# A change to a kernel

A Trainium2 kernel in raw Bass. Each change is traced through the code before it is run; then its result is given, and at the end why.

## The inputs

The reference program's inputs, by name, type and shape:

~~~text
x: float32 [4, 512, 288]
cond_1152: float32 [4, 288]
L0_cond_P: float32 [288, 64]
L0_cond_W: float32 [2016, 288]
L0_cond_b: float32 [2016]
L1_cond_W_qkv: float32 [288, 864]
L1_cond_b_qkv: float32 [864]
L1_cond_W_proj: float32 [288, 288]
L1_cond_b_proj: float32 [288]
L1_cond_W_fc1: float32 [288, 1152]
L1_cond_b_fc1: float32 [1152]
L1_cond_W_fc2: float32 [1152, 288]
L1_cond_b_fc2: float32 [288]
L1_cond_W_ada: float32 [288, 1728]
L1_cond_b_ada: float32 [1728]
L2_cond_w_qkv: float32 [288, 864]
L2_cond_b_qkv: float32 [864]
L2_cond_w_proj: float32 [288, 288]
L2_cond_b_proj: float32 [288]
L2_cond_qn_g: float32 [18]
L2_cond_qn_b: float32 [18]
L2_cond_kn_g: float32 [18]
L2_cond_kn_b: float32 [18]
L2_cond_w1: float32 [288, 1152]
L2_cond_b1: float32 [1152]
L2_cond_w2: float32 [1152, 288]
L2_cond_b2: float32 [288]
L2_cond_w_ada: float32 [288, 1728]
L2_cond_b_ada: float32 [1728]
L3_cond_w_adaln: float32 [288, 1728]
L3_cond_b_adaln: float32 [1728]
L3_cond_w_qkv: float32 [288, 864]
L3_cond_b_qkv: float32 [864]
L3_cond_w_proj: float32 [288, 288]
L3_cond_b_proj: float32 [288]
L3_cond_w_gate: float32 [288, 4]
L3_cond_w1: float32 [4, 288, 1152]
L3_cond_b1: float32 [4, 1152]
L3_cond_w2: float32 [4, 1152, 288]
L3_cond_b2: float32 [4, 288]
~~~

## The kernel

This version passes the check below. Parts that the changes do not touch are left out, as marked.

~~~python
from contextlib import ExitStack
import numpy as np
import concourse.bass as bass
from concourse import mybir
F32 = mybir.dt.float32
F32R = mybir.dt.float32r
ALU = mybir.AluOpType
ACT = mybir.ActivationFunctionType
AX = mybir.AxisListType.X
B, N, C = 4, 512, 288
H, HD = 16, 18
FF = 4 * C
D = 64
LAYERS = 3
EXPERTS = (1, 1, 4)
TT = N // 128
FT = FF // 128
NM = 3
MROWS = (126, 126, 36)
SCALE = float(HD) ** -0.5
LN_EPS, QK_EPS = 1e-6, 1e-5
VW = HD + 1
ORDER = [7 * m + j for j in range(7) for m in range(NM) if 7 * m + j < H]
START = [ORDER.index(j) for j in range(7)]
WIDTH = [len([m for m in range(NM) if 7 * m + j < H]) for j in range(7)]
# ... lines 26 to 29 left out
STEPS = 4 * B
SQUARINGS, DEGREE = 14, 6
ROUNDS = DEGREE - 1 + SQUARINGS
EBASE = [sum(EXPERTS[:l]) for l in range(LAYERS + 1)]
BANK = ("ln", "q", "k", "v", "qtok", "ktok", "max", "proj")
PLAIN = (
    [(2, "ln", 1, 2), (4, "q", 1, 0), (5, "q", 1, 1), (6, "q", 1, 2), (7, "k", 1, 0)],
    [(0, "k", 1, 1), (3, "k", 1, 2), (4, "proj", -1, 0), (6, "proj", -1, 1)],
    [(0, "proj", -1, 2), (2, "proj", -1, 3), (4, "v", 1, 0), (6, "v", 1, 1)] + [(4 + t, "stats", 2, t) for t in range(TT)],
    [(0, "v", 1, 2), (0, "mean", 2, 0), (2, "v", 1, 3), (2, "scale", 2, 0), (3, "scale", 2, 1), (4, "ln", 2, 0),
     (6, "ln", 2, 1)])
NORMED = (
    [(1, "kvar", 1, 1), (3, "ktok", 1, 2), (4, "q", 1, 0), (5, "kvar", 1, 2), (5, "ktok", 1, 3), (5, "q", 1, 1),
     (6, "q", 1, 2), (6, "proj", -1, 0), (7, "kvar", 1, 3), (7, "proj", -1, 1)],
    [(t, "stats", 2, t) for t in range(TT)] +
    [(0, "proj", -1, 2), (1, "k", 1, 0), (3, "k", 1, 1), (4, "k", 1, 2), (4, "proj", -1, 3), (4, "mean", 2, 0),
     (5, "v", 1, 0), (5, "v", 1, 1), (5, "scale", 2, 0), (6, "v", 1, 2), (6, "v", 1, 3), (6, "scale", 2, 1),
     (7, "ln", 2, 0)],
    [(0, "ln", 2, 1), (3, "ln", 2, 2), (4, "qtok", 2, 0), (5, "qvar", 2, 0), (6, "qtok", 2, 1), (7, "qvar", 2, 1)],
    [(0, "qtok", 2, 2), (2, "qvar", 2, 2), (3, "qtok", 2, 3), (5, "qvar", 2, 3), (5, "ktok", 2, 0), (7, "kvar", 2, 0),
     (7, "ktok", 2, 1)])
def plan(layer, s):
    b, g = divmod(s, 4)
# ... lines 53 to 71 stand in the diff
            if (kind, t) != ("k", 1):
                out.append((at, kind + "var", 1, t))
    return sorted(out, key=lambda x: x[0])
EPILOGUE = [("out", STEPS - 1, k) for k in range(4)] + [("proj", B - 1, t) for t in range(TT)]
def all_order(layer):
    seq = prologue(layer) + [x[1:] for x in warm_up(layer)]
    for s in range(STEPS):
        seq += [x[1:] for x in plan(layer, s)]
    return seq + EPILOGUE
def misc_order(layer):
    return [key for key in all_order(layer) if key[0] in BANK]
def norm_plan(layer, b, f):
    if f == 1 and EXPERTS[layer] > 1:
        return [("gate", b, 0)]
    if f >= 6 and b + 1 < B:
        return [("ln", b + 1, f - 6)]
    return []
def norm_order(layer):
    seq = [("ln", 0, c) for c in range(3)]
    for b in range(B):
        for f_ in range(FT):
            seq += norm_plan(layer, b, f_)
    return seq
def number(orders):
    out, n = [], 0
    for seq in orders:
        out.append({key: n + i for i, key in enumerate(seq)})
        n += len(seq)
    return out
def build(nc, a, out):
    with ExitStack() as ctx:
        def sb(name, shape, dt=F32, where=ctx):
            return where.enter_context(nc.sbuf_tensor(name, shape, dt))
        ps = ctx.enter_context(nc.psum_tensor("ps", [128, 8, 512], F32))
        gate_rows = nc.dram_tensor("gate_rows", (LAYERS, B, 2, C), F32).ap()
        X = sb("X", [128, B * TT, C])
        ident = sb("ident", [128, 128])
        ada = sb("ada", [128, LAYERS, 3, 4, B])
        stats = sb("stats", [128, TT, 6])
# ... lines 111 to 127 left out
        WA = sb("WA", [128, LAYERS, 3, 6 * C], F32, p0)
        bacol = sb("bacol", [128, LAYERS, 3, 4], F32, p0)
        barow = sb("barow", [B, LAYERS, 2, C], F32, p0)
        grow = sb("grow", [B, LAYERS, 2, C], F32, p0)
# ... lines 132 to 150 left out
        Q3 = sb("Q3", [100, H, N], F32R, pa)
        mrow = Q3[96:100, 0, :]
        K3 = sb("K3", [96, H, N], F32R, pa)
        stage = sb("stage", [126, 2, 2, NM, N], F32R, pa)
        Pr = sb("Pr", [128, 2, 4, N], F32, pa)
        V = sb("V", [128, 2, TT, 320], F32, pa)
        HQ = sb("HQ", [128, 5, N], F32R, pa)
        WQ = sb("WQ", [128, 5, 3 * C], F32R, pa)
# ... lines 159 to 164 left out
        qkcol = sb("qkcol", [126, 2, NM, 2], F32, pa)
# ... lines 166 to 172 left out
        RawQ = Pr[:, :, :, :].rearrange("p a h n -> p (a h n)")[:, 0:9 * C].rearrange("p (s n) -> p s n", s=3)
# ... lines 174 to 197 left out
        ada_in = [sem(f"ada_in{l}") for l in range(LAYERS)]
# ... lines 199 to 232 left out
        wq_in = sem("wq_in")
        wq_split = sem("wq_split")
        wp_in = sem("wp_in")
        gate_in = sem("gate_in")
# ... lines 237 to 239 left out
        misc_full = sem("misc_full")
        misc_free = sem("misc_free")
# ... lines 242 to 252 left out
        staged = sem("staged")
# ... lines 254 to 259 left out
        att_zero = sem("att_zero")
# ... lines 261 to 270 left out
        norm_full = sem("norm_full")
# ... lines 272 to 278 left out
        qk_in = [sem(f"qk_in{j}") for j in range(7)]
        MISC = number([misc_order(l) for l in range(LAYERS)])
        NORM = number([norm_order(l) for l in range(LAYERS)])
        held = []
        for l in range(LAYERS):
# ... lines 284 to 289 stand in the diff
            return steps[0]
        pool_steps = [0]
        def pool_step():
            pool_steps[0] += 1
            return pool_steps[0]
# ... lines 295 to 298 left out
        def parts(dst, c):
            if c < 2:
                return dst[:, c, :], dst[:, 2 + c, :], slice(0, 128)
            return dst[0:96, 4, :], dst[32:64, 4, :], slice(32, 64)
        def low_of(eng, kind, i, k, h):
            if kind == "ln":
                hi, lo, rows = parts(HQ, k)
                high = hi if k < 2 else HQ[32:64, 4, :]
                return eng.tensor_tensor(lo, act32[rows, h % 2, :], high.bitcast(F32), ALU.subtract)
# ... lines 308 to 313 stand in the diff
        @block.sync
        def _(sp):
            sp.dma_start(Psb[:, 0:2, :], a["P"][0:256, :].rearrange("(s p) d -> p s d", p=128)).then_inc(p_in, 16)
            sp.dma_start(Psb[0:32, 2, :], a["P"][256:C, :]).then_inc(p_in, 16)
            sp.dma_start(T[:, :], a["P"][0:D, :]).then_inc(p_in, 16)
# ... lines 319 to 326 left out
            for l in range(LAYERS):
# ... lines 328 to 330 left out
            sp.wait_ge(ada_ev, 5 * LAYERS)
            for l in range(LAYERS):
                sp.dma_start(gate_rows[l], grow[:, l, :, :]).then_inc(gate_out, 16)
            sp.wait_ge(gate_out, 16 * LAYERS)
            phase_end(sp)
            def load3(dst, src, landed):
                sp.dma_start(dst[:, 0:2, :], src[0:256, :].rearrange("(s p) n -> p s n", p=128)).then_inc(landed, 16)
                for r in range(3):
                    sp.dma_start(dst[32 * r:32 * r + 32, 2, :], src[256:C, :]).then_inc(landed, 16)
            def wide(src):
                return src.broadcast_to([128, C])
            for l in range(LAYERS):
                phase_begin(sp, 2 * l + 1)
                load3(RawQ, a["w_qkv"][l], wq_in)
                sp.dma_start(WP[:, :, :], a["w_proj"][l]).then_inc(wp_in, 16)
                sp.dma_start(qkcol[:, :, :, :], a["qkcol"][l]).then_inc(wp_in, 16)
                sp.dma_start(vrow[:, :], wide(a["vrow"][l:l + 1])).then_inc(wp_in, 16)
                sp.dma_start(prow[:, :], wide(a["prow"][l:l + 1])).then_inc(wp_in, 16)
                for i in range(2):
                    sp.dma_start(qkrow[:, i, :], wide(a["qkrow"][l, i:i + 1])).then_inc(wp_in, 16)
# ... lines 351 to 361 stand in the diff
                                stage[HD * j:HD * j + HD, qk, part, 0:WIDTH[j], :].bitcast(F32)).then_inc(qk_in[j], 16)
                def place_max(s):
                    sp.wait_ge(misc_free, MISC[l]["max", s, 0] + 1)
# ... lines 365 to 372 stand in the diff
                    b, g = divmod(s, 4)
                    if g == 0 and b > 0:
                        place(b, 5)
                        place(b, 6)
                    if s + 1 < STEPS:
                        place_max(s + 1)
                    if b + 1 < B:
                        if g == 1:
                            sp.wait_ge(staged, 6 * (4 * l + b + 2))
                            place(b + 1, 0)
                        if g == 2:
                            place(b + 1, 1)
                            place(b + 1, 2)
                        if g == 3:
                            place(b + 1, 3)
                            place(b + 1, 4)
                phase_end(sp)
                phase_begin(sp, 2 * l + 2)
                E = EXPERTS[l]
# ... lines 392 to 413 left out
            phase_begin(sp, 2 * LAYERS + 1)
# ... lines 415 to 425 left out
        def _(pool):
# ... lines 427 to 445 left out
            def norm_root(i):
                pool.wait_ge(var_ready, i + 1)
                pool.tensor_scalar(var4[:, :], mv[:, :, 1], LN_EPS, None, ALU.add).then_inc(pool_done, 1)
                pool.wait_ge(pool_done, pool_step())
                pool.tensor_tensor(rstd[:, :], var4[:, :], neghalf[:, 0:TT], ALU.pow).then_inc(rstd_ready, 1)
                pool.wait_ge(rstd_ready, i + 1)
# ... lines 452 to 467 left out
            def head_roots(qk, b, t):
# ... lines 469 to 475 left out
                    return
                pool.tensor_tensor(r, v, neghalf[:, :], ALU.pow).then_inc(pool_done, 1)
                pool.wait_ge(pool_done, pool_step())
                x = heads_of(qk)[:, t, :].rearrange("p (h e) -> p h e", e=HD)
                pool.tensor_tensor(x, x, per_head(r), ALU.mult).then_inc(qn_ready, 1)
# ... lines 481 to 487 stand in the diff
                pool.wait_ge(pool_done, pool_step())
                pool.memset(V[:, :, :, :], 1.0).then_inc(att_zero, 1)
# ... lines 490 to 496 stand in the diff
                            pool.wait_ge(act_split, 3 * (4 * l + b) + k + 1)
                        else:
                            pool.wait_ge(staged, 6 * (4 * l + b) + 3 * "qk".index(kind) + k + 1)
                    if kind in ("qtok", "ktok") and b > 0:
                        center("qk".index(kind[0]), b, k)
                    if kind in ("qvar", "kvar"):
                        head_roots("qk".index(kind[0]), b, k)
# ... lines 504 to 510 stand in the diff
                        pool.wait_ge(norm_free, NORM[l]["ln", b, c] + 1)
# ... lines 512 to 517 stand in the diff
            dve.memset(ps[0:D, 6, 0:B * D], 0.0).then_inc(skew_zero, 1)
            dve.wait_ge(p_in, 96)
            dve.wait_ge(consts, 5)
            dve.wait_ge(silu_exp, 1)
            dve.tensor_scalar(cexp[:, :, :], cexp[:, :, :], 1.0, None, ALU.add).then_inc(dve_done, 1)
            dve.wait_ge(dve_done, step())
# ... lines 524 to 580 left out
            def ada_add(l):
                dve.wait_ge(ada_mm, l + 1)
                dve.wait_ge(ada_b_in, 16 * (1 + LAYERS))
                n = 8 * B
                for rows, lo, hi in ((128, 0, 2), (96, 2, 3)):
                    dve.tensor_tensor(
                        ada[0:rows, l, lo:hi, :, :].rearrange("p c v b -> p (c v) b"),
                        ps[0:rows, 4, 4 * B * lo:4 * B * hi].rearrange("p (x b) -> p x b", b=B),
                        bacol[0:rows, l, lo:hi, :].rearrange("p c v -> p (c v)").unsqueeze(2).broadcast_to(
                            [rows, 4 * (hi - lo), B]), ALU.add).then_inc(ada_ev, 1)
                dve.wait_ge(ada_ev, 5 * l + 2)
                for rows, lo, hi in ((128, 0, 2), (96, 2, 3)):
                    for c in range(lo, hi):
                        x = ada[0:rows, l, c, 1::2, :]
                        ins = dve.tensor_scalar(x, x, 1.0, None, ALU.add)
                ins.then_inc(ada_ev, 1)
                for i, bank in ((0, 5), (1, 7)):
                    dve.tensor_tensor(grow[:, l, i, :], ps[0:B, bank, 0:C], barow[:, l, i, :], ALU.add).then_inc(ada_ev, 1)
            for j in range(D):
# ... lines 600 to 602 left out
                for at, kind, *args in BACKGROUND:
                    if kind == "turn" and j == at:
                        skew_add()
                    if kind == "turn" and j == at + 1:
                        skew_scale()
                    if kind == "ada" and at == j - 1:
# ... lines 609 to 625 left out
            def norm_stats(b, t):
                dve.bn_stats(stats[:, t, :], X[:, TT * b + t, :]).then_inc(dve_done, 1)
                step()
            def norm_mean():
                dve.wait_ge(dve_done, steps[0])
                for t in range(TT):
                    dve.bn_aggr(mv[:, t, :], stats[:, t, :]).then_inc(dve_done, 1)
                    step()
                dve.wait_ge(dve_done, steps[0])
                dve.tensor_copy(rowt0[:, 0:TT], mv[:, :, 0]).then_inc(var_ready, 1)
            def norm_scale(i, b, tiles):
                dve.wait_ge(rstd_ready, i + 1)
                for t in tiles:
                    dve.tensor_scalar(xn[:, t, 0:C], X[:, TT * b + t, :], mv[:, t, 0:1], rstd[:, t:t + 1],
                                      ALU.subtract, ALU.mult).then_inc(dve_done, 1)
                    step()
                dve.wait_ge(dve_done, steps[0])
                for r in range(2):
                    dve.tensor_copy(xn[:, tiles[0]:tiles[-1] + 1, C + 32 * r:C + 32 * r + 32],
                                    xn[:, tiles[0]:tiles[-1] + 1, C - 32:C]).then_inc(xn_ready, 1)
            def norm(i, b, free):
                for t in range(TT):
                    norm_stats(b, t)
                norm_mean()
                free()
                norm_scale(i, b, (0, 1))
                norm_scale(i, b, (2, 3))
            def split_weights(dst, src, c):
                if c < 2:
                    dve.tensor_copy(dst[:, c, :], src[:, :]).then_inc(dve_done, 1)
                    dve.wait_ge(dve_done, step())
                    return dve.tensor_tensor(dst[:, 2 + c, :], src[:, :], dst[:, c, :].bitcast(F32), ALU.subtract)
                dve.tensor_copy(dst[0:96, 4, :], src[0:96, :]).then_inc(dve_done, 1)
                dve.wait_ge(dve_done, step())
                return dve.tensor_tensor(dst[64:96, 4, :], src[64:96, :], dst[64:96, 4, :].bitcast(F32), ALU.subtract)
            for l in range(LAYERS):
                M, W = MISC[l], NORM[l]
# ... lines 663 to 665 left out
                def work(kind, i, k):
                    if kind == "max":
                        return
                    if kind == "stats":
                        norm_stats(i, k)
                        return
                    if kind == "mean":
                        norm_mean()
                        return
                    if kind == "scale":
                        if i > 0 and k == 0:
                            dve.wait_ge(misc_full, M["ln", i - 1, 2] + 1)
                        norm_scale(8 * l + i, i, (2 * k, 2 * k + 1))
                        return
                    if kind == "out":
                        if k == 0:
                            dve.wait_ge(av_done, 4 * (STEPS * l + i + 1))
                            if i > 0:
                                dve.wait_ge(ot_ready, STEPS * l + i)
                            dve.transpose(oTok[:, :, :].rearrange("p c e -> p (c e)"), ps[:, 6, :]).then_inc(o_out, 1)
                        elif k == 1:
                            dve.wait_ge(o_out, STEPS * l + i + 1)
                            dve.reciprocal(rsum[:, :], oTok[:, :, HD]).then_inc(o_rec, 1)
                        elif k == 2:
                            dve.wait_ge(o_rec, STEPS * l + i + 1)
                            dve.tensor_tensor(oTok[:, :, :], oTok[:, :, :],
                                              rsum[:, :].unsqueeze(2).broadcast_to([128, 16, 32]), ALU.mult).then_inc(o_mul, 1)
                        else:
                            dve.wait_ge(o_mul, STEPS * l + i + 1)
                            if i >= 5:
                                dve.wait_ge(misc_full, M["proj", (i - 5) // 4, TT - 1] + 1)
                            dve.transpose(oT[:, i % 5, :], oTok[:, :, :].rearrange("p c e -> p (c e)")).then_inc(ot_ready, 1)
                        return
                    if kind in ("qvar", "kvar"):
                        qk = "qk".index(kind[0])
# ... lines 701 to 716 left out
                        dve.tensor_reduce(qstat[:, 2, k, :], sq, AX, ALU.add).then_inc(qk_var, 1)
                        if i == 0:
                            for w in ([v - 1] if k > 0 else []) + ([v] if k == TT - 1 else []):
                                dve.wait_ge(qk_root, w + 1)
                                y = heads_of(qk)[:, w % TT, :].rearrange("p (h e) -> p h e", e=HD)
# ... lines 722 to 735 stand in the diff
                                dve.wait_ge(att_zero, 2 * (l + 1))
                            if i >= 2:
                                dve.wait_ge(av_done, 4 * (STEPS * l + 4 * (i - 1)))
                        dve.tensor_tensor(
                            V[:, i % 2, k, 0:H * VW].rearrange("p (h e) -> p h e", e=VW)[:, :, 0:HD],
                            bank[:, 0:C].rearrange("p (h e) -> p h e", e=HD),
                            vrow[:, :].rearrange("p (h e) -> p h e", e=HD), ALU.add).then_inc(misc_free, 1)
                    elif kind == "proj":
                        x = ptmp[:, :]
                        dve.wait_ge(dve_done, steps[0])
                        dve.tensor_tensor(x, bank[:, 0:C], prow[:, :], ALU.add).then_inc(misc_free, 1)
                        dve.wait_ge(misc_free, n + 1)
# ... lines 748 to 751 left out
                    elif kind in ("qtok", "ktok"):
                        qk = "qk".index(kind[0])
                        t = heads_of(qk)[:, k, :]
                        if k == 0 and i > 0:
                            dve.wait_ge(misc_full, M["qk"[qk], i - 1, NM - 1] + 1)
                        dve.tensor_tensor(t, bank[:, 0:C], qkrow[:, qk, :], ALU.add).then_inc(misc_free, 1)
                        dve.wait_ge(misc_free, n + 1)
                        dve.tensor_reduce(qstat[:, 0, k, :], t.rearrange("p (h e) -> p h e", e=HD),
                                          AX, ALU.add).then_inc(qk_sum, 1)
                def negmax_unit(s, i):
                    n = 16 * (STEPS * l + s) + i
                    if i == 0 and s >= 2:
                        dve.wait_ge(misc_full, M["max", s - 2, 0] + 1)
                    dve.wait_ge(a_full, n + 1)
                    dve.tensor_reduce(negmax[:, s % 2, i % 4, i // 4:i // 4 + 1], ps[:, 3 + n % 3, :],
# ... lines 767 to 779 stand in the diff
                            work(*key)
                    negmax_unit(i // 16, i % 16)
                for s in range(STEPS):
                    for u in range(8):
                        for at, *key in plan(l, s):
                            if at == u:
                                work(*key)
                        if s + 2 < STEPS:
                            negmax_unit(s + 2, 2 * u)
                            negmax_unit(s + 2, 2 * u + 1)
                for key in EPILOGUE:
                    work(*key)
                dve.wait_ge(dve_done, steps[0])
                phase_end(dve)
                phase_begin(dve, 2 * l + 2)
# ... lines 795 to 801 stand in the diff
                    k = (EBASE[l] + e) % 2
                    dve.wait_ge(w_raw[n % 2], raw_total(n))
                    src = raw[:, n % 2, :]
                    if e > 0:
                        dve.wait_ge(acc_full, 4 * B * (EBASE[l] + e - 1)) if e > 1 or l > 0 else None
# ... lines 807 to 824 left out
                def split_hidden(n):
                    dve.wait_ge(f_free, n + 1)
                    if n >= 3:
                        U, ft = divmod(n - 3, FT)
                        if ft < FT - 1:
                            dve.wait_ge(g_used, (FT - 1) * U + ft + 1)
# ... lines 831 to 854 left out
                def choose(b):
                    dve.wait_ge(norm_full, W["gate", b, 0] + 1)
                    dve.tensor_copy(lg[:, :, :], ps[:, 7, 0:4 * TT].rearrange("p (t e) -> p t e", e=4)).then_inc(norm_free, 1)
                    dve.wait_ge(norm_free, W["gate", b, 0] + 1)
# ... lines 859 to 867 left out
                    def w(i, j):
                        p = pairs.index((i, j))
# ... lines 870 to 893 left out
                def weigh(b):
                    dve.wait_ge(cw_exp, b + 1)
                    dve.tensor_tensor(tmp4[:, 1, :, :], tmp4[:, 1, :, :], chosen[:, :, :], ALU.mult).then_inc(dve_done, 1)
                    dve.wait_ge(dve_done, step())
                    dve.tensor_reduce(top[:, 0, :], tmp4[:, 1, :, :], AX, ALU.add).then_inc(dve_done, 1)
                    dve.wait_ge(dve_done, step())
                    dve.reciprocal(top[:, 1, :], top[:, 0, :]).then_inc(dve_done, 1)
                    dve.wait_ge(dve_done, step())
# ... lines 902 to 908 stand in the diff
                    piece(0, q)
                dve.wait_ge(wg_in, wg_in_total(l))
                if E > 1:
                    for c in range(3):
                        split_weights(Wg, rawg[:, c, :], c).then_inc(wg_split, 1)
                units = [(e, b) for e in range(E) for b in range(B)]
                for v, (e, b) in enumerate(units):
                    U = B * EBASE[l] + v
                    for ft in range(FT):
                        if e == 0:
                            if ft == 4 and b + 1 < B:
                                mlp_norm(b + 1)
                            for kind, i, c in norm_plan(l, b, ft):
                                if kind == "gate":
# ... lines 923 to 928 stand in the diff
                        if e + 1 < E and b > 0 and ft in (3, 6):
                            piece(e + 1, 2 * (b - 1) + (ft == 6))
                finish(B * EBASE[l] + len(units) - 1, *units[-1])
                phase_end(dve)
        @block.scalar
        def _(act):
            act.wait_ge(p_in, 96)
            act.activation(cexp[:, :, :], ccol[:, :, :], ACT.Exp, scale=-1.0).then_inc(silu_exp, 1)
            def xt_copy(b, c):
                n = 3 * b + c
                rows = 128 if c < 2 else 32
# ... lines 940 to 942 left out
                act.activation(XT[0:rows, c, :], ps[0:rows, 4, :], ACT.Copy).then_inc(xt_ev, 1)
# ... lines 944 to 946 left out
            def exp_copy(r):
                act.wait_ge(exp_mm, 2 * r + 2)
                k = 1.0 / (DEGREE - 1 - r) if r < DEGREE - 1 else 1.0
                act.activation(EF[:, (r + 1) % 2].rearrange("p x b j -> p (x b j)"), ps[0:D, 6, :],
                                               ACT.Copy, scale=k).then_inc(exp_ev, 1)
            for at, kind, *args in BACKGROUND:
# ... lines 953 to 968 left out
            def hold(where, l, key):
                h = HELD[(l, where, *key)]
                if h >= 2:
# ... lines 972 to 974 left out
                    elif pk[0] == "ln":
                        act.wait_ge(act_split, 3 * (4 * pl + pk[1]) + pk[2] + 1)
                    else:
                        act.wait_ge(staged, 6 * (4 * pl + pk[1]) + 3 * "qk".index(pk[0]) + pk[2] + 1)
                return act32[:, h % 2, :]
            for l in range(LAYERS):
                M, W = MISC[l], NORM[l]
                phase_begin(act, 2 * l + 1)
                act.wait_ge(wp_in, 96 * (l + 1))
                def work(kind, i, k):
                    n = M[kind, i, k]
                    if kind == "max":
                        act.wait_ge(misc_full, n + 1)
                        if STEPS * l + i > 0:
                            act.wait_ge(mrow_in, 64 * (STEPS * l + i))
                        act.activation(mrow, ps[0:4, 7, :], ACT.Copy).then_inc(misc_free, 1)
                    elif kind == "ln":
                        act.wait_ge(misc_full, n + 1)
                        rows = 128 if k < 2 else 96
                        if k == 0 and i > 0:
# ... lines 995 to 1002 stand in the diff
                        rows, qk = MROWS[k], "qk".index(kind)
                        if kind == "q" and k == 0 and i > 0:
                            for placed in qk_in:
# ... lines 1006 to 1013 stand in the diff
                    if n == 16 * STEPS * l:
                        act.wait_ge(wq_split, 3 * (l + 1))
                    act.wait_ge(b_full, n + 1)
                    if u % 4 == 0 and v >= 2:
                        act.wait_ge(av_done, v - 1)
                    act.activation(Pr[:, (u // 4) % 2, u % 4, :], ps[:, n % 3, :], ACT.Exp, scale=SCALE).then_inc(b_free, 1)
                for key in prologue(l) + [x[1:] for x in warm_up(l)]:
                    if key[0] in BANK:
                        work(*key)
                for s in range(STEPS):
                    for u in range(8):
                        for at, *key in plan(l, s):
                            if at == u and key[0] in BANK:
                                work(*key)
# ... lines 1028 to 1032 left out
                E = EXPERTS[l]
                gelu = ACT.Gelu if l == 1 else ACT.Gelu_apprx_tanh
                def take_norm(b, c):
                    rows = 128 if c < 2 else 96
                    act.wait_ge(norm_full, W["ln", b, c] + 1)
                    dst = hold("mlp", l, ("ln", b, c))
                    shift, scale = ada[0:rows, l, c, 2, b:b + 1], ada[0:rows, l, c, 3, b:b + 1]
                    act.activation(dst[0:rows, :], ps[0:rows, 7, :], ACT.Identity, bias=shift, scale=scale)
                    act.activation(parts(HM[:, b], c)[0], ps[0:rows, 7, :], ACT.Identity,
                                   bias=shift, scale=scale).then_inc(norm_free, 1)
                for c in range(3):
                    take_norm(0, c)
                for v in range(E * B):
                    e, b = divmod(v, B)
                    for ft in range(FT):
                        n = FT * (B * EBASE[l] + v) + ft
                        if e == 0:
                            for kind, i, c in norm_plan(l, b, ft):
                                if kind == "ln":
                                    take_norm(i, c)
                            if E > 1 and ft == 2:
# ... lines 1054 to 1058 left out
                        act.activation(g32[:, n % 2, :], ps[:, 4 + n % 3, :], gelu,
                                                       bias=b1col[:, e, ft:ft + 1]).then_inc(f_free, 1)
                phase_end(act)
        @block.tensor
        def _(pe):
# ... lines 1064 to 1099 left out
            def skew_columns(j0, j1):
# ... lines 1101 to 1104 left out
                for j in range(j0, j1):
                    at = j * (j - 1) // 2
                    for c in range(3):
                        ins = mm(o[0:j, :, j], Wsk[0:KD[c], c, at:at + j], csil[0:KD[c], c, :], start=c == 0, stop=c == 2)
# ... lines 1109 to 1115 left out
            def exp_half(r, x):
# ... lines 1117 to 1121 left out
                for b in range(B):
                    at = 256 * x + D * b
                    left = BB[:, 1 - x, b, :] if r < DEGREE - 1 else cur[:, 1 - x, b, :]
                    one = ident[0:D, 0:D] if r < DEGREE - 1 else ident2[:, :]
                    o = ps[0:D, 6, at:at + D]
# ... lines 1127 to 1129 left out
            def ada_products(l):
# ... lines 1131 to 1137 left out
                for c in range(3):
                    for v in range(4):
                        for r in range(1 if c < 2 else 3):
                            rows = 128 if c < 2 else 32
                            at = C * vec[v] + 128 * c
                            for k in range(3):
                                mm(ps[32 * r:32 * r + rows, 4, B * (4 * c + v):B * (4 * c + v) + B],
                                   WA[0:KD[k], l, k, at:at + rows], csil[0:KD[k], k, :], start=k == 0, stop=k == 2)
                for i, bank in ((0, 5), (1, 7)):
                    for k in range(3):
                        ins = mm(ps[0:B, bank, 0:C], csil[0:KD[k], k, :], WA[0:KD[k], l, k, C * (2 + 3 * i):C * (3 + 3 * i)],
# ... lines 1149 to 1153 left out
            for j in range(D):
                if j + 1 < D:
                    spread_gram(j + 1)
                for at, kind, *args in BACKGROUND:
                    if at == j:
                        background[kind](*args)
                spread_top(j)
            for at, kind, *args in BACKGROUND:
                if at >= D:
# ... lines 1163 to 1171 left out
            pe.wait_ge(ada_ev, 5 * LAYERS)
# ... lines 1173 to 1189 left out
                    ins = mm(o, lhs(w, h, KROWS[w]), rhs(w, h, KROWS[w]), start=p == 0, stop=p == 6)
                return ins
            for l in range(LAYERS):
                M, W = MISC[l], NORM[l]
                phase_begin(pe, 2 * l + 1)
                pe.wait_ge(wp_in, 96 * (l + 1))
# ... lines 1196 to 1203 stand in the diff
                        for t in range(TT):
                            ins = pe.transpose(bank[0:rows, 128 * t:128 * t + 128], xn[:, t, 128 * k:128 * k + rows], ident[:, :])
                    elif kind in ("q", "k") and l == 1:
                        qk = "qk".index(kind)
                        pe.wait_ge(qn_ready, 2 * TT * i + TT * (qk + 1))
                        src = rowt if qk else QN
                        for t in range(TT):
                            ins = pe.transpose(bank[0:MROWS[k], 128 * t:128 * t + 128], src[:, t, 126 * k:126 * k + MROWS[k]],
                                               ident[:, :])
                    elif kind in ("q", "k"):
                        pe.wait_ge(act_split, 3 * (4 * l + i) + 3)
                        pe.wait_ge(wq_split, 3 * (l + 1))
                        at = C * "qk".index(kind) + 126 * k
                        ins = seven(bank[0:MROWS[k], :], lambda w, h, r: WQ[0:r, w, at:at + MROWS[k]],
                                    lambda w, h, r: HQ[0:r, h, :])
                    elif kind in ("v", "qtok", "ktok"):
                        pe.wait_ge(act_split, 3 * (4 * l + i) + 3)
                        pe.wait_ge(wq_split, 3 * (l + 1))
                        at = C * "qkv".index(kind[0])
                        ins = seven(bank[:, 0:C], lambda w, h, r: HQ[0:r, h, 128 * k:128 * k + 128],
                                    lambda w, h, r: WQ[0:r, w, at:at + C])
                    elif kind == "max":
                        pe.wait_ge(a_free, 16 * (STEPS * l + i + 1))
                        for t in range(TT):
                            ins = pe.transpose(bank[0:4, 128 * t:128 * t + 128], negmax[:, i % 2, t, :], ident[:, :])
                    elif kind == "proj":
                        pe.wait_ge(ot_ready, STEPS * l + 4 * i + 4)
                        for g in range(4):
                            ins = mm(bank[:, 0:C], oT[:, (4 * i + g) % 5, 128 * k:128 * k + 128], WP[:, g, :],
                                     start=g == 0, stop=g == 3)
                    ins.then_inc(misc_full, 1)
                def query_scores(s, i):
                    n = 16 * (STEPS * l + s) + i
# ... lines 1237 to 1242 left out
                    mm(ps[:, 3 + n % 3, :], Q3[0:QK_ROWS, h, 128 * t:128 * t + 128], K3[0:QK_ROWS, h, :],
                                       start=True, stop=True).then_inc(a_full, 1)
                def key_scores(s, u):
                    n = 16 * (STEPS * l + s) + u
                    if u == 0:
                        pe.wait_ge(mrow_in, 64 * (STEPS * l + s + 1))
# ... lines 1249 to 1251 left out
                    mm(ps[:, n % 3, :], K3[0:QROW + 1, h, 128 * t:128 * t + 128], Q3[0:QROW + 1, h, :],
                       start=True, stop=True).then_inc(b_full, 1)
                def values(s, t):
                    n = STEPS * l + s
                    pe.wait_ge(b_free, 16 * n + 4 * t + 4)
                    if t == 0:
                        pe.wait_ge(misc_free, M["v", s // 4, TT - 1] + 1)
                        if n > 0:
                            pe.wait_ge(o_out, n)
                    for i in range(4):
                        at = VW * (4 * (s % 4) + i)
                        ins = mm(ps[32 * i:32 * i + 32, 6, :], V[:, s // 4 % 2, t, at:at + 32], Pr[:, t % 2, i, :],
                                 start=t == 0, stop=t == TT - 1)
                    ins.then_inc(av_done, 1)
                for key in prologue(l):
                    if key[0] in BANK:
                        work(*key)
                for i in range(32):
                    for at, *key in warm_up(l):
                        if at == i and key[0] in BANK:
                            work(*key)
                    query_scores(i // 16, i % 16)
                for s in range(STEPS):
                    for u in range(8):
                        for at, *key in plan(l, s):
                            if at == u and key[0] in BANK:
                                work(*key)
                        for i in (2 * u, 2 * u + 1):
                            key_scores(s, i)
                            if s + 2 < STEPS:
# ... lines 1282 to 1286 left out
                values(STEPS - 1, TT - 1)
                for key in EPILOGUE:
                    if key[0] in BANK:
                        work(*key)
                phase_end(pe)
                phase_begin(pe, 2 * l + 2)
                E = EXPERTS[l]
                def norm_work(kind, b, c):
                    n = W[kind, b, c]
                    if n > 0:
                        pe.wait_ge(norm_free, n)
                    if kind == "ln":
                        pe.wait_ge(xn_ready, 4 * (8 * l + 4 + b + 1))
                        rows = 128 if c < 2 else 96
                        for t in range(TT):
                            ins = pe.transpose(ps[0:rows, 7, 128 * t:128 * t + 128], xn[:, t, 128 * c:128 * c + rows], ident[:, :])
# ... lines 1303 to 1308 left out
                    ins.then_inc(norm_full, 1)
                def hidden(e, b, ft):
                    n, k = FT * (B * (EBASE[l] + e) + b) + ft, (EBASE[l] + e) % 2
                    if ft == 0:
# ... lines 1313 to 1316 left out
                    seven(ps[:, 4 + n % 3, :], lambda w, h, r: W1[0:r, k, w, 128 * ft:128 * ft + 128],
                                          lambda w, h, r: HM[0:r, b, h, :]).then_inc(f_full, 1)
                def back(e, b, ft):
                    U, k = B * (EBASE[l] + e) + b, (EBASE[l] + e) % 2
                    n = FT * U + ft
                    pe.wait_ge(g_ready, 2 * (n + 1))
                    if ft == 0:
                        pe.wait_ge(w_split, 12 * (EBASE[l] + e) + 12)
                    for t in range(TT):
                        if ft == 0 and U > 0:
                            pe.wait_ge(acc_free, TT * (U - 1) + t + 1)
                        for p, (x, w) in enumerate(((0, 0), (1, 0), (0, 1))):
                            ins = mm(ps[:, t, 0:C], G[:, n % 3, x, 128 * t:128 * t + 128], W2[:, k, w, ft, :],
                                     start=ft == 0 and p == 0, stop=ft == FT - 1 and p == 2)
                        if ft == FT - 1:
                            ins.then_inc(acc_full, 1)
                    if ft < FT - 1:
                        ins.then_inc(g_used, 1)
                for c in range(3):
                    norm_work("ln", 0, c)
                tiles = [(e, b, ft) for e in range(E) for b in range(B) for ft in range(FT)]
                for v, (e, b, ft) in enumerate(tiles):
                    if e == 0:
                        for key in norm_plan(l, b, ft):
                            norm_work(*key)
                    hidden(e, b, ft)
# ... lines 1343 to 1347 left out
BACKGROUND = sorted(
# ... lines 1349 to 1352 left out
    [(36 + 10 * l, "ada", l) for l in range(LAYERS)], key=lambda x: x[0])
_INS = (["x", "P", "PT", "Wsk", "bsk", "cond", "ada_bcol", "ada_brow", "ada_w", "w_qkv", "w_proj", "qkcol", "vrow",
         "prow", "qkrow", "w_gate"] + [f"{n}_{l}" for l in range(LAYERS) for n in ("w1", "b1", "w2", "b2")])
def layout(inputs):
# ... lines 1357 to 1372 left out
    for c, rows in enumerate((128, 128, 32)):
        o["cond"][:rows, c, :] = g["cond_1152"].T[128 * c:128 * c + rows]
    heads = np.array([HD * h + d for h in ORDER for d in range(HD)])
    o["ada_bcol"] = np.zeros((128, LAYERS, 3, 4), f32)
    o["ada_brow"] = np.zeros((LAYERS, 2, C), f32)
    o["ada_w"] = np.zeros((LAYERS, C, 6 * C), f32)
    o["w_qkv"] = np.zeros((LAYERS, C, 3 * C), f32)
# ... lines 1380 to 1384 left out
    for l in range(LAYERS):
# ... lines 1386 to 1401 left out
        for qk in range(2):
# ... lines 1403 to 1410 left out
        E = EXPERTS[l]
# ... lines 1412 to 1428 left out
~~~

## The check

Each version is built for the chip and then run in the instruction-level simulator with its race detector on. The run must end, and the outputs must be finite and agree with the reference within bounds. A version can fail by a data race, a semaphore race, a deadlock, NaN or inf, wrong values, a read of memory that it has not written, or a refusal by the build. The simulator fills memory that was never written with NaN and refuses most reads of bytes that still belong to an earlier tile.

## Change 1, to the kernel above

~~~diff
--- before.py
+++ after.py
@@ -53,19 +53,26 @@
     out = [(1, "max", s + 1, 0)] if s + 1 < STEPS else []
     if s > 0:
         out += [(u, "out", s - 1, k) for k, u in enumerate((1, 2, 2, 3))]
+    if s == STEPS - 2:
+        out += [(2 * t, "stats2", 0, t) for t in range(TT)]
+    if s == STEPS - 1:
+        out += [(0, "mean2", 0, 0), (4, "scale2", 0, 0), (5, "scale2", 0, 1)]
     out += [(u, kind, b + d, k) for u, kind, d, k in (NORMED if layer == 1 else PLAIN)[g] if 0 <= b + d < B]
     return sorted(out, key=lambda x: x[0])
 def prologue(layer):
-    out = [("stats", 0, t) for t in range(TT)] + [("mean", 0, 0), ("scale", 0, 0), ("scale", 0, 1)]
-    out += [("ln", 0, c) for c in range(3)]
+    def norm(b):
+        return [("stats", b, t) for t in range(TT)] + [("mean", b, 0), ("scale", b, 0), ("scale", b, 1)]
+    out = (norm(0) if layer == 0 else []) + [("split", 0, 0)] + [("ln", 0, c) for c in range(3)] + [("zero", 0, 0)]
     if layer == 1:
         out += [(qk + kind, 0, t) for qk in "qk" for t in range(TT) for kind in ("tok", "var")]
-    return out + [(qk, 0, i) for qk in "qk" for i in range(NM)]
+    else:
+        out += norm(1)
+    out += [(qk, 0, i) for qk in "qk" for i in range(NM)] + [("v", 0, t) for t in range(TT)]
+    return out + (norm(1) if layer == 1 else [])
 def warm_up(layer):
-    out = [(17, "max", 0, 0)] + [(2 * t, "v", 0, t) for t in range(TT)] + [(t, "stats", 1, t) for t in range(TT)]
-    out += [(4, "mean", 1, 0), (6, "scale", 1, 0), (7, "scale", 1, 1)] + [(8 + 2 * c, "ln", 1, c) for c in range(3 if layer == 1 else 2)]
+    out = [(17, "max", 0, 0)] + [(2 + 2 * c, "ln", 1, c) for c in range(3 if layer == 1 else 2)]
     if layer == 1:
-        at = 14
+        at = 9
         for kind, t in [("q", t) for t in range(TT)] + [("k", 0), ("k", 1)]:
             out.append((at, kind + "tok", 1, t))
             at += 3
@@ -284,6 +291,9 @@
             held += [(l, "att", *k) for k in misc_order(l) if k[0] in ("ln", "q", "k")]
             held += [(l, "mlp", *k) for k in norm_order(l) if k[0] == "ln"]
         HELD = {k: i for i, k in enumerate(held)}
+        def shared(l, key):
+            first = [k for k in prologue(l) if k[0] in BANK]
+            return 6 if tuple(key) in first and first.index(tuple(key)) % 2 else 7
         steps = [0]
         def step():
             steps[0] += 1
@@ -308,6 +318,11 @@
             rows, qk = MROWS[k], "qk".index(kind)
             return eng.tensor_tensor(stage[0:rows, qk, 1, k, :], act32[0:rows, h % 2, :],
                                      stage[0:rows, qk, 0, k, :].bitcast(F32), ALU.subtract)
+        def two_banks(l, key):
+            first = [k for k in prologue(l) if k[0] in BANK]
+            return key in first[1:] and all(k[0] in ("ln", "q", "k") for k in (key, first[first.index(key) - 1]))
+        def low_engine(l, kind, i):
+            return "vector" if l == 1 or (kind == "ln" and i == 0) else "pool"
         def bc3(ap, n):
             return ap.unsqueeze(1).broadcast_to([ap.shape[0], n, ap.shape[1]])
         block = ctx.enter_context(nc.Block())
@@ -351,11 +366,12 @@
                 for b in range(B):
                     sp.dma_start(gbc[:, b, :], wide(gate_rows[l, b, 0:1, :])).then_inc(gate_in, 16)
                 sp.wait_ge(att_zero, 2 * (l + 1))
-                def place(b, j):
+                def place(b, j, which=(0, 1)):
                     if b > 0:
                         g = (START[j] + WIDTH[j] - 1) // 4
                         sp.wait_ge(b_full, 16 * (STEPS * l + 4 * (b - 1) + g + 1))
-                    for qk, dst in ((0, Q3), (1, K3)):
+                    for qk in which:
+                        dst = (Q3, K3)[qk]
                         for r, part in ((QR0, 0), (QR1, 1 - qk), (QR2, qk)):
                             sp.dma_start(
                                 dst[r:r + HD, START[j]:START[j] + WIDTH[j], :].bitcast(F32),
@@ -365,8 +381,13 @@
                     for i in range(4):
                         sp.dma_start(
                             Q3[QROW:QROW + 1, 4 * (s % 4) + i, :].bitcast(F32), Q3[96 + i:97 + i, 0, :].bitcast(F32)).then_inc(mrow_in, 16)
+                sp.wait_ge(staged, 6 * 4 * l + 3)
+                for j in range(2):
+                    place(0, j, (0,))
                 sp.wait_ge(staged, 6 * (4 * l + 1))
-                for j in range(7):
+                for j in range(2):
+                    place(0, j, (1,))
+                for j in range(2, 7):
                     place(0, j)
                 place_max(0)
                 for s in range(STEPS):
@@ -481,7 +502,8 @@
                 pool.wait_ge(qn_ready, n + 1)
             for l in range(LAYERS):
                 phase_begin(pool, 2 * l + 1)
-                norm_root(8 * l)
+                if l == 0:
+                    norm_root(8 * l)
                 pool.memset(K3[0:64, :, :].bitcast(F32), 0.0).then_inc(pool_done, 1)
                 pool.wait_ge(pool_done, pool_step())
                 pool.memset(K3[64:96, :, :].bitcast(F32), 1.0).then_inc(pool_done, 1)
@@ -490,7 +512,9 @@
                 for kind, b, k in all_order(l):
                     if kind == "mean" and b > 0:
                         norm_root(8 * l + b)
-                    if kind in ("ln", "q", "k") and l != 1:
+                    if kind == "mean2":
+                        norm_root(8 * l + 4)
+                    if kind in ("ln", "q", "k") and low_engine(l, kind, b) == "pool":
                         pool.wait_ge(misc_free, MISC[l][kind, b, k] + 1)
                         low_of(pool, kind, b, k, HELD[l, "att", kind, b, k]).then_inc(act_split if kind == "ln" else staged, 1)
                         if kind == "ln":
@@ -504,7 +528,8 @@
                 phase_end(pool)
                 phase_begin(pool, 2 * l + 2)
                 for b in range(B):
-                    norm_root(8 * l + 4 + b)
+                    if b > 0:
+                        norm_root(8 * l + 4 + b)
                     for c in range(3):
                         hi, lo, rows = parts(HM[:, b], c)
                         high = hi if c < 2 else HM[32:64, b, 4, :]
@@ -512,6 +537,8 @@
                         pool.tensor_tensor(lo, act32[rows, HELD[l, "mlp", "ln", b, c] % 2, :], high.bitcast(F32),
                                            ALU.subtract).then_inc(hm_ready, 1)
                         pool.wait_ge(hm_ready, 3 * (4 * l + b) + c + 1)
+                if l + 1 < LAYERS:
+                    norm_root(8 * (l + 1))
                 phase_end(pool)
         @block.vector
         def _(dve):
@@ -722,14 +749,35 @@
                                 dve.tensor_tensor(y, y, qstat[:, 3, w % TT, :].unsqueeze(2).broadcast_to([128, H, HD]),
                                                   ALU.mult).then_inc(qn_ready, 1)
                         return
+                    if kind == "split":
+                        dve.wait_ge(wq_in, 64 * (l + 1))
+                        for c in range(3):
+                            split_weights(WQ, RawQ[:, c, :], c).then_inc(wq_split, 1)
+                        return
+                    if kind == "zero":
+                        dve.memset(Q3[0:96, :, :].bitcast(F32), 0.0).then_inc(att_zero, 1)
+                        dve.wait_ge(wp_in, 96 * (l + 1))
+                        dve.wait_ge(gate_in, 16 * B * (l + 1))
+                        return
+                    if kind == "stats2":
+                        norm_stats(0, k)
+                        return
+                    if kind == "mean2":
+                        norm_mean()
+                        return
+                    if kind == "scale2":
+                        if k == 0:
+                            dve.wait_ge(misc_full, M["ln", B - 1, 2] + 1)
+                        norm_scale(8 * l + 4, 0, (2 * k, 2 * k + 1))
+                        return
                     n = M[kind, i, k]
                     if kind in ("ln", "q", "k"):
-                        if l == 1:
+                        if low_engine(l, kind, i) == "vector":
                             dve.wait_ge(misc_free, n + 1)
                             low_of(dve, kind, i, k, HELD[l, "att", kind, i, k]).then_inc(act_split if kind == "ln" else staged, 1)
                         return
                     dve.wait_ge(misc_full, n + 1)
-                    bank = ps[:, 7, :]
+                    bank = ps[:, shared(l, (kind, i, k)), :]
                     if kind == "v":
                         if k == 0:
                             if i == 0:
@@ -767,13 +815,6 @@
                                                       AX, ALU.max, negate=True).then_inc(a_free, 1)
                 for key in prologue(l):
                     work(*key)
-                    if key == ("scale", 0, 1):
-                        dve.wait_ge(wq_in, 64 * (l + 1))
-                        for c in range(3):
-                            split_weights(WQ, RawQ[:, c, :], c).then_inc(wq_split, 1)
-                        dve.wait_ge(wp_in, 96 * (l + 1))
-                        dve.wait_ge(gate_in, 16 * B * (l + 1))
-                        dve.memset(Q3[0:96, :, :].bitcast(F32), 0.0).then_inc(att_zero, 1)
                 for i in range(32):
                     for at, *key in warm_up(l):
                         if at == i:
@@ -795,7 +836,7 @@
                 E = EXPERTS[l]
                 def mlp_norm(b):
                     def free():
-                        dve.wait_ge((norm_full if b else misc_full), (W["ln", b - 1, 2] if b else M["ln", B - 1, 2]) + 1)
+                        dve.wait_ge(norm_full, W["ln", b - 1, 2] + 1)
                     norm(8 * l + 4 + b, b, free)
                 def piece(e, q):
                     n = 6 * (EBASE[l] + e) + q
@@ -902,7 +943,6 @@
                     dve.tensor_tensor(cw[:, b, :, :], tmp4[:, 1, :, :],
                                             top[:, 1, :].unsqueeze(2).broadcast_to([128, TT, 4]), ALU.mult).then_inc(dve_done, 1)
                     dve.wait_ge(dve_done, step())
-                mlp_norm(0)
                 for q in range(3):
                     piece(0, q)
                 for q in range(3, 6):
@@ -923,6 +963,8 @@
                                     choose(i)
                             if E > 1 and ft == 3:
                                 weigh(b)
+                        if v == len(units) - 1 and ft == 5 and l + 1 < LAYERS:
+                            norm(8 * (l + 1), 0, lambda: dve.wait_ge(norm_full, W["ln", B - 1, 2] + 1))
                         split_hidden(FT * U + ft)
                         if ft == 1 and v > 0:
                             finish(U - 1, *units[v - 1])
@@ -995,8 +1037,8 @@
                             act.wait_ge(misc_full, M["v", i - 1, TT - 1] + 1)
                         shift, scale = ada[0:rows, l, k, 0, i:i + 1], ada[0:rows, l, k, 1, i:i + 1]
                         dst = hold("att", l, (kind, i, k))
-                        act.activation(dst[0:rows, :], ps[0:rows, 7, :], ACT.Identity, bias=shift, scale=scale)
-                        act.activation(parts(HQ, k)[0], ps[0:rows, 7, :], ACT.Identity,
+                        act.activation(dst[0:rows, :], ps[0:rows, shared(l, (kind, i, k)), :], ACT.Identity, bias=shift, scale=scale)
+                        act.activation(parts(HQ, k)[0], ps[0:rows, shared(l, (kind, i, k)), :], ACT.Identity,
                                        bias=shift, scale=scale).then_inc(misc_free, 1)
                     elif kind in ("q", "k"):
                         act.wait_ge(misc_full, n + 1)
@@ -1006,8 +1048,8 @@
                                 act.wait_ge(placed, 96 * (4 * l + i))
                         dst = hold("att", l, (kind, i, k))
                         bias, scale = qkcol[0:rows, qk, k, 1:2], qkcol[0:rows, qk, k, 0:1] if l == 1 else 1.0
-                        act.activation(dst[0:rows, :], ps[0:rows, 7, :], ACT.Identity, bias=bias, scale=scale)
-                        act.activation(stage[0:rows, qk, 0, k, :], ps[0:rows, 7, :], ACT.Identity,
+                        act.activation(dst[0:rows, :], ps[0:rows, shared(l, (kind, i, k)), :], ACT.Identity, bias=bias, scale=scale)
+                        act.activation(stage[0:rows, qk, 0, k, :], ps[0:rows, shared(l, (kind, i, k)), :], ACT.Identity,
                                        bias=bias, scale=scale).then_inc(misc_free, 1)
                 def exp_unit(s, u):
                     n, v = 16 * (STEPS * l + s) + u, 4 * (STEPS * l + s) + u // 4
@@ -1196,8 +1238,8 @@
                 def work(kind, i, k):
                     n = M[kind, i, k]
                     if n > 0:
-                        pe.wait_ge(misc_free, n)
-                    bank = ps[:, 7, :]
+                        pe.wait_ge(misc_free, n - 1 if two_banks(l, (kind, i, k)) else n)
+                    bank = ps[:, shared(l, (kind, i, k)), :]
                     if kind == "ln":
                         pe.wait_ge(xn_ready, 4 * (8 * l + i + 1))
                         rows = 128 if k < 2 else 96
~~~

### Trace

1. Hunks in order.
 - `plan`, `prologue`, `warm_up`: new keys `stats2`, `mean2`, `scale2`, `split`, `zero`. `norm(1)` and the four `v` of batch 0 move into the prologue. Warm-up `ln` runs at 2, 4, 6 and layer 1 tokens start at 9.
 - `shared` and `two_banks`: prologue products alternate PSUM banks 7 and 6.
 - `low_engine`: the low part of `ln` batch 0 moves from Pool to VectorE in layers 0 and 2.
 - SP: `place` takes `which`; q parts of j = 0, 1 go after three `staged`.
 - Pool: `norm_root` calls move, for `var_ready` and `rstd_ready`.
 - VectorE: inline split and zero code become `work` branches. `mlp_norm(0)` becomes stats2/mean2/scale2, and the next layer's batch 0 norm runs in the last MLP unit.
 - ScalarE and TensorE: bank choice, and `misc_free` waits of n-1.

2. Which bank does each prologue key get? In layer 0, `first` is ln0 (7), ln1 (6), ln2 (7), q0 (6), q1 (7), q2 (6), k0 (7), k1 (6), k2 (7), v0 (6), v1 (7), v2 (6), v3 (7). Layer 1 has ln at 0..2, eight tok at 3..10, q/k at 11..16 and v at 17..20. The producer uses `bank = ps[:, shared(l, (kind, i, k)), :]`. VectorE uses the same expression for v, proj and tok, and both activations of ln, q and k use it too. `max` is not in `first`, so it gets bank 7, matching ScalarE's `ps[0:4, 7, :]`.

3. Is `misc_free >= n-1` enough? Layer 0 q0 has n = 3 and waits for 2: ln0 and ln1 are freed. Bank 6 was last ln1's, so it is free, while ScalarE may still read ln2 in bank 7. Different banks may be accessed together, by the Trainium skill's PSUM page.
 Can a mixed set of engines meet the count? In layer 1, q1 waits n-1, whose last increment is ktok3's by VectorE. q0 was not two-banked, because its predecessor is a tok, so TensorE had already waited for ktok3. Elsewhere n-1 and n-2 are both ScalarE's, on a FIFO queue. The first key of a layer is excluded by `first[1:]`, and every v waits n. Counts are unambiguous.

4. Does bank 6 clash with its other users? `values` at t == 0 waits `misc_free, M["v", s // 4, TT - 1] + 1`, which covers every prologue read of bank 6. Query scores use 3..5 and key scores 0..2. The MLP hidden banks 4..6 belong to the previous phase, behind `phase_end`/`phase_begin`, whose bodies are left out but which already separated bank reuse such as 4 and 5. The first warm-up key (ln batch 1) takes bank 7 with a full n wait. No collision.

5. Low part of ln batch 0 on VectorE, layer 0. It waits `misc_free, n + 1`, which follows both activations, and reads `act32` and the high part. Chunk 2 takes `act32` rows 32:64, `HQ[32:64, 4]` and output `[32:64, 4]`: one quadrant, so the two-SBUF-input hazard does not arise. `act_split` is raised by VectorE for counts 1..3 and by Pool from 4. Is that ordered? Pool's ln batch 1 needs that key's `misc_free`; TensorE emitted it after q0, which waited `act_split` 3. Ordered. ScalarE's `hold` waits on the same counts whichever engine raises them.

6. VectorE order in layer 0: norm(0), split, ln lows, zero, norm(1), q/k (returned at once), v. Does norm(1) deadlock? `scale` k = 0 waits `misc_full` of ln(0,2), already sent. `rstd_ready` 2 comes from Pool, whose walk skips ln batch 0 and meets `mean` batch 1 before q. Pool's memsets stand behind `norm_root(0)`, which needs only norm(0)'s `var_ready` from VectorE, first in its order. `zero` raises `att_zero` before waiting `wp_in` and `gate_in`, and SP issues those DMAs before it waits `att_zero`. No cycle.

7. v in the prologue writes V, which waits `att_zero, 2 * (l + 1)`, so both Pool's fill of V and VectorE's own Q3 clear are done. HQ reuse by ln batch 1 waits `misc_full, M["v", i - 1, TT - 1] + 1`, now earlier in the order and still before ln batch 1. RawQ lies in Pr; the first exp waits `wq_split, 3 * (l + 1)`.

8. SP: `staged >= 24l + 3` means q chunks 0..2, because q precedes k in the prologue on one staging engine per layer. Each j then gets 3 + 3 DMAs, still 96 per batch on `qk_in[j]`. K placement of j = 0, 1 waits 24l + 6. Both clears precede through `att_zero`.

9. Layer 1 puts norm(1) after q, k and v. Does its `rowt0` or `xn` write damage token data? The declarations of `rowt`, `QN`, `rowt0` and `ptmp` are left out. If they alias, VectorE's v work has waited `misc_full` beyond k2, so the transposes of QN and rowt are complete. The warm-up tokens at 9 follow ln batch 1 at 6, also on TensorE. Batch 1's qtok waits `M["q", 0, 2]`.

10. The MLP batch 0 norm. Step 14 runs stats2 at u = 0, 2, 4, 6 on X batch 0, whose proj finished in batch 1. Later proj calls begin with `dve.wait_ge(dve_done, steps[0])`. Step 15 has mean2 at 0 and scale2 at 4 and 5. Indices: means give `var_ready` 8l+1..8l+4, mean2 gives 8l+5, and Pool's `mean2` branch calls `norm_root(8l+4)`. xn reuse waits `M["ln", 3, 2] + 1`. TensorE's MLP ln batch 0 waits `xn_ready` 4(8l+5), which scale2's four increments reach. Pool's MLP loop skips b = 0, so no root is done twice.
 Could the epilogue proj overwrite xn? It writes `ptmp`; its declaration is not printed, so whether it overlaps xn is undecided. No printed line shows an overlap.

11. Next layer's norm, at v = last, ft = 5. For E = 1, v = 3: batch 0's `finish` ran at v = 1, ft = 1, two units earlier, so X batch 0 is final. For E = 4 it is v = 15, with batch 0 of the last expert finished at v = 13. The visibility wait inside `finish` is not printed; two further finishes lie between. Pool has run its four MLP batches, which depend only on the e = 0 norms, and reaches `norm_root(8(l+1))`. xn's last readers are covered by `norm_full` of ln(3,2). In layer l+1, Pool skips its first root, VectorE has no norm(0), and TensorE's ln waits `xn_ready` 4(8(l+1)+1): exactly reached. Layer 2 skips both sides.

12. Is `rstd` overwritten early? A new root waits `var_ready`, raised after `norm_mean` waits `dve_done` for all earlier scales. `mlp_norm` now runs only with b >= 1, so dropping its `misc_full` case is sound, and scale2 carries that wait.

13. Weighing. Counts, bank parity and phase-crossing norms all balance. The riskiest new access is TensorE writing one prologue bank while ScalarE still reads the other; `n - 1 if two_banks(...)` together with the alternation of `shared` closes it. What remains are the unprinted aliases of xn and the waits inside `finish`. The forecast is that the version passes.

Verdict before the run: it passes the check (chance of passing: 79 in 100).

### Result

The version passed the check.

## Why change 1 passed

A near version failed with a semaphore race:

~~~text
SemaphoreRace: PE (I-13407) waits for semaphore $149 misc_free >= 9, which can be met by Activation (I-8923) (incremented it to 9) and also by DVE (I-3616) (incremented it to 10): on hardware the wait may pass after either.
~~~

From that version to this one:

~~~diff
--- before.py
+++ after.py
@@ -319,4 +319,7 @@
             return eng.tensor_tensor(stage[0:rows, qk, 1, k, :], act32[0:rows, h % 2, :],
                                      stage[0:rows, qk, 0, k, :].bitcast(F32), ALU.subtract)
+        def two_banks(l, key):
+            first = [k for k in prologue(l) if k[0] in BANK]
+            return key in first[1:] and all(k[0] in ("ln", "q", "k") for k in (key, first[first.index(key) - 1]))
         def low_engine(l, kind, i):
             return "vector" if l == 1 or (kind == "ln" and i == 0) else "pool"
@@ -1235,7 +1238,6 @@
                 def work(kind, i, k):
                     n = M[kind, i, k]
-                    place = [k_ for k_ in prologue(l) if k_[0] in BANK].index((kind, i, k)) if (kind, i, k) in prologue(l) else 0
                     if n > 0:
-                        pe.wait_ge(misc_free, n - 1 if place > 0 else n)
+                        pe.wait_ge(misc_free, n - 1 if two_banks(l, (kind, i, k)) else n)
                     bank = ps[:, shared(l, (kind, i, k)), :]
                     if kind == "ln":
~~~

The change lets TensorE fill one of banks 6 and 7 while the other is still being read, so some waits drop to `n - 1`. The easiest place to break it is where the freeing engine changes.

In layer 0, v0 and v1 have n = 9 and n = 10. The near version used `n - 1 if place > 0 else n`, so v0 waited for 8 and v1 for 9. Once v0's product was out, ScalarE's release of k2 and VectorE's release of v0 had nothing ordering them. Either could supply the ninth increment. The message matches: `misc_free >= 9`, Activation to 9, DVE to 10. It names no key, but v1 is the only key whose wait in TensorE's `work` is for 9. Had VectorE come first, v1 could have overwritten bank 7 under ScalarE's reads of k2 (not run).

Here `two_banks` requires both the key and its predecessor to be `ln`, `q` or `k`, so v0 waits for 9 and v1 for 10. In layer 1, q0 follows ktok3 and also waits the full n, which orders VectorE's release before q1's reduced wait. The first key of a layer is excluded by `first[1:]`.

The deciding rule comes from the message: a semaphore wait must not be one that an increment it does not count can meet, unless that increment is ordered after the increments it counts or after the wait itself.

On a chip. No chip run of this version is shown, and a pass in the simulator leaves that open.

The trace in hindsight. Step 3 decided it: it tested whether mixed engines can meet the count and handled the ktok3 to q0 boundary and the v keys. Two claims there are false. The first is "Elsewhere n-1 and n-2 are both ScalarE's". For ln1 in layers 1 and 2, the increment numbered n-1, which its wait needs, comes from the previous layer's last proj on VectorE. The wait is safe because ln0 already waited for that full count. In layer 0, ln1 waits for 0. The second is that ScalarE may still read ln2 in bank 7 while q0 is written: q0 also waits for `act_split` 3, and VectorE's low part of ln2 raises that only after ScalarE has released ln2.

Step 11 is wrong that the next layer's norm runs at v = 15 for E = 4. Only layer 2 has four experts, and there `l + 1 < LAYERS` is false, so that norm runs only at the end of layers 0 and 1. Step 1 gives warm-up `ln` slots 2, 4 and 6 for every layer, but slot 6 is used in layer 1 only. Neither slip changes the verdict.

Steps 9, 10 and 11 left open the declarations of `rowt`, `QN`, `rowt0` and `ptmp`, any overlap with xn, and the waits in `finish`; step 4 leaned on the unprinted phase helpers. The pass settles these for the simulator only.

To carry over. When a second PSUM bank lets a producer wait for one release less on a shared counter, check each key where the releasing engine changes: the reduced wait is sound only if the increments it does not count are ordered after those it counts, or after the wait itself.
